# A change to a kernel

A Trainium2 kernel in raw Bass. Each change is traced through the code before it is run; then its result is given, and at the end why.

## The inputs

From the reference program:

~~~python
kernel_name = 'mk_xattn_ffn_d1_seqx_r8_d5d75f'
~~~

The reference program's inputs, by name, type and shape:

~~~text
x: float32 [8, 56, 128]
ctx_1024: float32 [8, 1500, 128]
L0_xattn_Wq: float32 [128, 1024]
L0_xattn_Wk: float32 [128, 1024]
L0_xattn_Wv: float32 [128, 1024]
L0_xattn_Wo: float32 [1024, 128]
L0_ffn_phi_w: float32 [2048, 128]
L0_ffn_phi_b: float32 [2048]
L0_ffn_expert_w: float32 [64, 128, 128]
L0_ffn_expert_b: float32 [64, 128]
~~~

## The kernel

This version passes the check below. Parts that the changes do not touch are left out, as marked.

~~~python
from contextlib import ExitStack
import concourse.bass as bass
from concourse import mybir
F32 = mybir.dt.float32
F32R = mybir.dt.float32r
ALU = mybir.AluOpType
ACT = mybir.ActivationFunctionType
AX = mybir.AxisListType
def xattn_softmoe_kernel(
    nc: bass.Bass,
    x: bass.AP,
    ctx_1024: bass.AP,
# ... lines 13 to 21 left out
):
    B, T, D = x.shape
    M = ctx_1024.shape[1]
    INNER = Wq.shape[1]
    DH = 64
    HEADS = INNER // DH
# ... lines 28 to 35 left out
    PT = 2 * T
    TOK = B * T
    EPS = 1e-5
    SCALE = DH ** -0.5
    N_EXP, _, H = expert_w.shape
    SLOTS = phi_w.shape[0]
    P_SLOT = SLOTS // N_EXP
    NS = SLOTS // 128
    EPT = 128 // P_SLOT
    NQ = TOK // PT
    LC = SLOTS // 512
# ... lines 47 to 54 left out
    with ExitStack() as ctx:
# ... lines 56 to 65 left out
        neghalf = sb("neghalf", [128, NQ])
        x_sb = sb("x_sb", [PT, NQ, D])
# ... lines 68 to 73 left out
        lnbuf = sb("lnbuf", [PT, NQ, 6])
        lnmv = sb("lnmv", [PT, NQ, 2])
        lnvar = sb("lnvar", [PT, NQ])
        lnrs = sb("lnrs", [PT, NQ])
        place = [(nc.sbuf_base + 63) // 64 * 64]
        def at(name, shape, dt, address):
            return nc.alloc_sbuf_tensor_at(name, shape, dt, offset=address)
# ... lines 81 to 85 left out
        def take(name, shape, dt=F32):
            address = place[0]
            place[0] += (nbytes(shape) + 31) // 32 * 32
            return at(name, shape, dt, address), address
# ... lines 90 to 102 left out
        ctx_th0, t0_at = take("ctx_th0", [D, M], F32R)
# ... lines 104 to 110 left out
        wqk, wqk_at = take("wqk", [D, HEADS, D])
# ... lines 112 to 121 left out
        wq_sb = at("wq_sb", [D, INNER], F32, pT_h_at)
        wk_sb = at("wk_sb", [D, INNER], F32, pT_h_at + KB4)
        wqT = at("wqT", [128, HEADS // 2, D], F32, pT_h_at + 2 * KB4)
        wkT = at("wkT", [128, HEADS // 2, D], F32, pT_h_at + 3 * KB4)
        xn = at("xn", [PT, NQ, D], F32, pT_h_at + 4 * KB4)
        wv_sb = at("wv_sb", [D, INNER], F32, pT_h_at + 3 * TILE)
        wo_sb = at("wo_sb", [128, HEADS // 2, D], F32, pT_h_at + 3 * TILE + KB4)
        wvT = at("wvT", [128, HEADS // 2, D], F32, pT_h_at + 3 * TILE + 2 * KB4)
        KB8 = 8192
        phi_sb = at("phi_sb", [128, NS, D], F32, wqk_at)
        x2n = at("x2n", [PT, NQ, D], F32, qk_raw_at)
        b_raw = at("b_raw", [128, BW], F32, qk_raw_at + 2048)
        logit = [at("logit0", [PT, SLOTS], F32, wqk_at), at("logit1", [PT, SLOTS], F32, t0_at + KB8),
                 at("logit2", [PT, SLOTS], F32, n0_at), at("logit3", [PT, SLOTS], F32, pT_h_at + KB8)]
        disp = [at("disp0", [PT, SLOTS], F32, t0_at), at("disp1", [PT, SLOTS], F32, t0_at + 2 * KB8),
                at("disp2", [PT, SLOTS], F32, pT_h_at), at("disp3", [PT, SLOTS], F32, pT_l_at + 2048)]
        comb = logit
        stats_at = [qk_raw_at + 2048, qk_raw_at + 2816, n0_at + KB8, n0_at + KB8 + 768]
        dmax = [at(f"dmax{q}", [PT, N_EXP], F32, stats_at[q]) for q in range(NQ)]
        dsum = [at(f"dsum{q}", [PT, N_EXP], F32, stats_at[q] + 256) for q in range(NQ)]
        cmax = [at(f"cmax{q}", [PT, P_SLOT], F32, stats_at[q] + 512) for q in range(NQ)]
        csum = [at(f"csum{q}", [PT, P_SLOT], F32, stats_at[q] + 640) for q in range(NQ)]
        combT = at("combT", [128, NS, TOK], F32, pT_h_at + 2 * KB8)
        ew = at("ew", [D, N_EXP, H], F32, pT_l_at + 3 * TILE)
        eb = at("eb", [128, NS, H], F32, n1_at)
        xt = at("xt", [128, NS, D], F32, wqk_at)
        xtT = at("xtT", [128, NS, 128], F32, t0_at)
        yt = at("yt", [128, NS, H], F32, t0_at + 2 * KB8)
        y2T = at("y2T", [H, TOK], F32, oT_at)
        out_sb = at("out_sb", [PT, NQ, D], F32, oT_at + 2048)
        xt_st = at("xt_st", [128, NS, 6], F32, rbc_at)
        xt_mv = at("xt_mv", [128, NS, 2], F32, rbc_at + 384)
        xt_var = at("xt_var", [128, NS], F32, rbc_at + 512)
        xt_rs = at("xt_rs", [128, NS], F32, rbc_at + 576)
        xt_nb = at("xt_nb", [128, NS], F32, rbc_at + 640)
        x_in = sem("x_in")
        wq_in = sem("wq_in")
        wk_in = sem("wk_in")
        wvo_in = sem("wvo_in")
        zeroed = sem("zeroed")
        ident_ready = sem("ident_ready")
# ... lines 163 to 200 left out
        eb_in = sem("eb_in")
# ... lines 202 to 213 left out
        logit_act = sem("logit_act")
        dmax_dve = sem("dmax_dve")
        cmax_dve = sem("cmax_dve")
        dsub_pool = sem("dsub_pool")
        csub_dve = sem("csub_dve")
        csub_pool = sem("csub_pool")
# ... lines 220 to 222 left out
        csum_dve = sem("csum_dve")
        drec_dve = sem("drec_dve")
        crec_dve = sem("crec_dve")
        disp_pool = sem("disp_pool")
        comb_pool = sem("comb_pool")
        comb_dve = sem("comb_dve")
        last_dmax = sem("last_dmax")
        last_dsub = sem("last_dsub")
# ... lines 231 to 233 left out
        last_disp = sem("last_disp")
        xt_pe = sem("xt_pe")
        combT_pe = sem("combT_pe")
        combT_act = sem("combT_act")
        clip_dve = sem("clip_dve")
        stat_dve = sem("stat_dve")
        mv_dve = sem("mv_dve")
        var_dve = sem("var_dve")
        rs_pool = sem("rs_pool")
# ... lines 243 to 254 left out
        x_v = x.rearrange("(q b) t d -> (b t) q d", b=2)
        out_v = out.rearrange("(q b) t d -> (b t) q d", b=2)
        S0, S1, S2, T0, T1, ACC, M0, M1 = range(8)
        def bank(k):
            return [scores[:, 0, :], scores[:, 1, :], scores[:, 2, :], turned[:, 0, :],
                    turned[:, 1, :], acc[:, :], misc[:, 0, :], misc[:, 1, :]][k]
        RING = (T0, T1, S1, S2)
        LOGIT_BANKS = ((M0, M1, M0, M1), (M1, M0, M1, M0), (M0, M1, M1, S1), RING)
        SLOT_BANKS = (S0, ACC, M1, M0)
        def blocks4(ap, w=128):
            return ap[:, 0:4 * w].rearrange("p (h c) -> p h c", h=4)
# ... lines 266 to 275 stand in the diff
            sp.dma_start(x_sb[:, :, :], x_v).then_inc(x_in, 16)
            for k in range(KB):
                chunks = slice(CPB * k, CPB * k + CPB)
                sp.dma_start(ctx_raw[:, chunks, :], ctx_v[0][:, chunks, :]).then_inc(ctx0_in[k], 16)
            def load_ctx(b):
                sp.wait_ge(ctxT_pe, KB * b)
                sp.wait_ge(ctx_nat, b)
                sp.dma_start(ctx_raw[:, :, :], ctx_v[b]).then_inc(ctx_in, 16)
            load_ctx(1)
            with sp.Fori(1, PAIRS) as i:
                load_ctx(2 * i)
# ... lines 287 to 294 left out
            eb_v = expert_b.rearrange("(k n) h -> n k h", n=EPT)
            for n in range(EPT):
                sp.dma_start(eb[n * P_SLOT:(n + 1) * P_SLOT, :, :],
                             eb_v[n].partition_broadcast(P_SLOT)).then_inc(eb_in, 16)
            for part, (q0, q1) in enumerate(PARTS):
                sp.wait_ge(out_dve, part + 1)
                sp.dma_start(out_v[:, q0:q1, :], out_sb[:, q0:q1, :]).then_inc(stored, 16)
            sp.wait_ge(stored, 16 * len(PARTS))
        @block.gpsimd
        def _(pool):
            gp = nc.gpsimd
            gp.memset(ident[:, :], 0.0).then_inc(zeroed, 1)
            gp.memset(zero[:, :], 0.0).then_inc(zeroed, 1)
            gp.memset(neghalf[:, :], -0.5).then_inc(zeroed, 1)
            pool.wait_ge(zeroed, 3)
            gp.affine_select(out=ident[:, :], in_=ident[:, :], compare_op=ALU.not_equal,
# ... lines 311 to 313 left out
            gp.tensor_tensor(pick[:, :], ident[:, 0:BR], ident[:, 32:32 + BR], ALU.add).then_inc(pick_ready, 1)
            def split_ctx(b, a, first=False):
# ... lines 316 to 321 left out
                gp.tensor_tensor(ctx_nh[a][:, :, :].rearrange("p j d -> p (j d)"),
                                 ctx_raw[:, :, :].rearrange("p j d -> p (j d)"),
                                 zero[0:CK, :].broadcast_to([CK, NC * D]), ALU.add).then_inc(nat_hi, 1)
                pool.wait_ge(nat_hi, b + 1)
                gp.tensor_tensor(ctx_nl[a][:, :, :], ctx_raw[:, :, :],
                                 ctx_nh[a][:, :, :].bitcast(F32), ALU.subtract).then_inc(ctx_nat, 1)
            def split_qk(i):
                pool.wait_ge(qk_lo, 4 * (i + 1))
                wait(pool, scores_pe, KB * 2 * NT * i)
                gp.tensor_tensor(qk_h[1][:, :, :].rearrange("p h t -> p (h t)"),
                                 qk_raw[:, :, :].rearrange("p h t -> p (h t)"),
                                 zero[:, :].broadcast_to([D, ROWS]), ALU.add).then_inc(qkb_hi, 1)
                pool.wait_ge(qkb_hi, i + 1)
                gp.tensor_tensor(qk_l[1][:, :, :], qk_raw[:, :, :],
                                 qk_h[1][:, :, :].bitcast(F32), ALU.subtract).then_inc(qkb_lo, 1)
# ... lines 337 to 344 left out
            def root(n, q0, q1):
                pool.wait_ge(ln_var, n + 1)
                gp.tensor_tensor(lnrs[:, q0:q1], lnvar[:, q0:q1], neghalf[0:PT, q0:q1],
                                 ALU.pow).then_inc(ln_rs, 1)
            def by_expert(ap):
                return ap[:, :].rearrange("p (n s) -> p n s", n=N_EXP)
            def dispatch_shift(q):
                pool.wait_ge(dmax_dve, q + 1)
                gp.tensor_tensor(by_expert(disp[q]), by_expert(logit[q]),
                                 dmax[q][:, :].unsqueeze(2).broadcast_to([PT, N_EXP, P_SLOT]),
                                 ALU.subtract).then_inc(dsub_pool, 1)
            def dispatch_scale(q):
                pool.wait_ge(drec_dve, q + 1)
                gp.tensor_tensor(by_expert(disp[q]), by_expert(disp[q]),
# ... lines 359 to 365 stand in the diff
                                 ALU.mult).then_inc(comb_pool, 1)
            split_qk(LAST)
            pool.wait_ge(qkb_lo, PAIRS)
            gp.memset(b_raw[:, :], 0.0).then_inc(bias_zero, 1)
            root(1, 0, 2)
            split_ctx(B - 1, 1)
            pool.wait_ge(bias_in, 32)
            gp.tensor_tensor(b_hl[:, :], b_raw[:, :], zero[:, :].broadcast_to([128, BW]),
                             ALU.add).then_inc(bias_hi, 1)
# ... lines 375 to 400 stand in the diff
            tr = nc.tensor.transpose
            def turn_ctx(b, k, m, first=False):
                if first:
                    pe.wait_ge(ctx0_in[k], 16)
                else:
                    pe.wait_ge(ctx_in, 16 * b)
                for c in range(CPB):
                    last = tr(misc[:, m, CK * c:CK * c + CK], ctx_raw[:, CPB * k + c, :], ident[0:CK, 0:CK])
                last.then_inc(ctxT_pe, 1)
            def make_qk(i, r, m):
                for c in range(4):
# ... lines 412 to 428 left out
            turn_weight(wq_sb, 0, S0)
# ... lines 430 to 432 left out
            for q in range(NQ):
                last = tr(bank(ACC)[:, PT * q:PT * q + PT], xn[:, q, :], ident[0:PT, 0:PT])
# ... lines 435 to 443 left out
            head_products(wqT, wkT, 1, ACC)
# ... lines 445 to 483 left out
            def spread_rden(a, grp, m):
                t0, t1 = GROUPS[grp]
                for t in range(t0, t1):
                    last = tr(misc[:, m, 128 * (t - t0):128 * (t - t0) + 128],
                              rden[:, a * NT + t:a * NT + t + 1].broadcast_to([128, 128]), ident[:, :])
# ... lines 489 to 507 left out
            def logits(q, c):
                o = bank(LOGIT_BANKS[q][c])[0:PT, :]
                mm(o, x2nT[:, PT * q:PT * q + PT], phiT[:, 512 * c:512 * c + 512], start=True, stop=False)
                for e in range(512 // BW):
                    row = 512 // BW * c + e
                    last = mm(o[:, BW * e:BW * e + BW], pick[:, row:row + 1].broadcast_to([128, PT]),
                              b_hl[:, :], start=False, stop=(e == 512 // BW - 1))
                last.then_inc(logit_pe, 1)
            def early(a, t, mid):
                b = B - 2 + a
                at_ = (a, t, mid)
                if at_ == (0, 0, True):
                    pe.wait_ge(rbc_act, 2 * b - 1)
                    pe.wait_ge(y_act, 2)
                    turn_y(0, 2, M0)
                if at_ == (0, 0, False):
# ... lines 524 to 526 left out
                if at_ == (0, 1, True):
                    pe.wait_ge(phi_cp, 1)
                    turn_phi(1, M1)
                if at_ == (0, 2, True):
                    pe.wait_ge(rbc_act, 2 * b)
                    turn_phi(2, M0)
                if at_ == (0, 3, True):
                    pe.wait_ge(phi_cp, 3)
                    turn_phi(3, M0)
                if at_ == (0, 4, True):
                    pe.wait_ge(ctxT_lo, KB * (b + 1) + 1)
                    turn_x2n(1, 0, 2, M1)
                if at_ == (0, 5, True):
# ... lines 540 to 545 left out
                if at_ == (0, 6, True):
                    pe.wait_ge(ctxT_lo, KB * (b + 1) + 3)
                    logits(0, 1)
                if at_ == (1, 0, True):
                    pe.wait_ge(y_act, LAST)
                    logits(0, 2)
                if at_ == (1, 0, False):
                    pe.wait_ge(rbc_act, 2 * b - 1)
                    logits(0, 3)
                if at_ == (1, 1, True):
                    pe.wait_ge(logit_act, 3)
                    turn_y(2, LAST, M0)
                if at_ == (1, 2, True):
                    pe.wait_ge(rbc_act, 2 * b)
                    logits(1, 0)
                if at_ == (1, 2, False):
                    pe.wait_ge(x1_dve, 2)
                    logits(1, 1)
                if at_ == (1, 3, True):
                    pe.wait_ge(logit_act, LC + 1)
                    logits(1, 2)
                if at_ == (1, 3, False):
                    pe.wait_ge(logit_act, LC + 2)
                    logits(1, 3)
                if at_ == (1, 4, True):
                    pe.wait_ge(logit_act, LC + 3)
                    turn_x2n(2, 2, LAST, M1)
                if at_ == (1, 5, True):
                    pe.wait_ge(logit_act, 2 * LC)
                    pe.wait_ge(x2nT_act, 2)
                    logits(2, 0)
                if at_ == (1, 5, False):
                    logits(2, 1)
                if at_ == (1, 6, True):
                    pe.wait_ge(logit_act, 2 * LC + 2)
                    logits(2, 2)
            def half(i, a, first=False, last=False):
                b = i * 2 + a
                ending = isinstance(i, int) and i == LAST
                for t in range(NT):
# ... lines 586 to 600 left out
                    if first:
                        if t == 0:
# ... lines 603 to 607 left out
                            turn_weight(wv_sb, 0, ACC)
# ... lines 609 to 612 left out
                        if t == 1:
                            pe.wait_ge(setup_act, 5)
                            turn_weight(wv_sb, 1, ACC)
                            pe.wait_ge(qk_lo, 2)
                            make_qk(0, 3, 1)
                        if t == 2:
                            pe.wait_ge(setup_dve, 6)
                            head_products(wvT, wo_sb, 0, ACC)
                            pe.wait_ge(qk_lo, 3)
                            head_products(wvT, wo_sb, 2, M0)
                            pe.wait_ge(qk_lo, 4)
                            turn_ctx(1, 0, 1)
                        if t == 3:
                            pe.wait_ge(setup_act, 6)
                            head_products(wvT, wo_sb, 1, ACC)
# ... lines 628 to 636 left out
                    elif t >= 4 and last:
                        share = (b, a, 0, range(4 * t - 16, 4 * t - 12))
                    elif t >= 4:
                        share = (b, a, 0, range(3 * t - 12, 3 * t - 9))
                    elif t == 0 and not first:
# ... lines 642 to 656 left out
                    if t == 1 and not first:
                        pe.wait_ge(rden_dve, b * 2)
                        pe.wait_ge(rbc_act, b * 2 - 1)
                        if ending:
                            pe.wait_ge(*((logit_act, LC) if a else (x1_dve, 1)))
                        spread_rden(1 - a, 1, a)
                    if 2 <= t <= 4 and not last and not first:
# ... lines 664 to 666 left out
                        elif k == 1:
                            wait(pe, rbc_act, b * 2)
                        elif a == 0:
# ... lines 670 to 687 left out
                    if t == 6:
# ... lines 689 to 695 left out
                        elif not last:
                            pe.wait_ge(qk_lo, (i + 1) * 4 + 3)
                        else:
                            pe.wait_ge(logit_act, 2 * LC + 1)
# ... lines 700 to 704 left out
            with pe.Fori(1, LAST) as i:
                half(i, 0)
                half(i, 1)
            half(LAST, 0)
            half(LAST, 1, last=True)
            def slots_in(q, r):
                for k in range(4 * r, 4 * r + 4):
                    last = mm(bank(SLOT_BANKS[r])[:, 128 * (k % 4):128 * (k % 4) + 128],
                              disp[q][:, 128 * k:128 * k + 128], x2n[:, q, :],
                              start=(q == 0 and k % 4 == 0), stop=(q == LAST),
                              skip_group_check=True)
# ... lines 716 to 732 stand in the diff
                                  ident[0:PT, 0:PT])
                    last.then_inc(combT_pe, 1)
            G = B * NT
            turn_probs(G - 1, 1, 0)
            turn_probs(G - 1, 1, 1)
            pe.wait_ge(logit_act, 2 * LC + 3)
            pe.wait_ge(rden_dve, 2 * B)
            spread_rden(1, 1, 1)
            turn_probs(G - 1, 1, 2)
            logits(2, 3)
            context_product(B - 1, 1, 1, range(NC))
            pe.wait_ge(oT_dve, 2 * B)
            project(0)
            project(1).then_inc(y_pe, 1)
            pe.wait_ge(disp_pool, 1)
            slots_in(0, 0)
            pe.wait_ge(y_act, PAIRS)
            turn_y(LAST, NQ, M0)
            slots_in(0, 1)
            pe.wait_ge(rbc_act, 2 * B)
            slots_in(0, 2)
            turn_x2n(3, LAST, NQ, M0)
            pe.wait_ge(x2nT_act, 3)
            pe.wait_ge(logit_act, 3 * LC)
# ... lines 757 to 776 stand in the diff
                last.then_inc(xtT_pe, 1)
            def experts(r):
                pe.wait_ge(xtT_act, r + 1)
                for k in range(4 * r, 4 * r + 4):
                    for e in range(EPT):
                        p = slice(P_SLOT * e, P_SLOT * e + P_SLOT)
                        last = mm(bank(SLOT_BANKS[r])[p, 128 * (k % 4):128 * (k % 4) + 128],
                                  xtT[:, k, p], ew[:, EPT * k + e, :], start=True, stop=True)
# ... lines 785 to 790 stand in the diff
                    last = mm(o, yt[:, k, :], combT[:, k, tokens], start=(k == 0), stop=(k == NS - 1))
                if r == 3:
                    last.then_inc(y2_pe, 1)
            def turn_y2(part):
                pe.wait_ge(y2_act, part + 1)
                q0, q1 = PARTS[part]
                for q in range(q0, q1):
                    last = tr(bank(OUT_BANKS[part])[0:PT, D * (q - q0):D * (q - q0) + D],
# ... lines 799 to 827 stand in the diff
            act.dma_start(wk_sb[:, :], Wk).then_inc(wk_in, 16)
            act.dma_start(wv_sb[:, :], Wv).then_inc(wvo_in, 16)
            act.dma_start(wo_sb[:, :, :], Wo.rearrange("(j p) n -> p j n", p=128)).then_inc(wvo_in, 16)
            act.wait_ge(ln_var, 1)
            nc.scalar.activation(lnvar[:, :], lnvar[:, :], ACT.Sqrt).then_inc(ln_std, 1)
            def copy_out(n, dst, k, scale=None):
                act.wait_ge(setup_pe, n)
                if scale:
                    return nc.scalar.mul(dst, blocks4(bank(k)), scale).then_inc(setup_act, 1)
                return nc.scalar.copy(dst, blocks4(bank(k))).then_inc(setup_act, 1)
            def hi_ctx(b, a, k, m):
# ... lines 839 to 863 left out
                act.wait_ge(y_pe, i + 1)
                nc.scalar.copy(yT[:, bass.ds(i * PT, PT)], misc[:, 0, 0:PT]).then_inc(y_act, 1)
            def copy_phi(n, k):
                act.wait_ge(phi_pe, n + 1)
                nc.scalar.copy(phiT[:, 512 * n:512 * n + 512], bank(k)).then_inc(phi_cp, 1)
            def copy_x2nT(n, q0, q1, k):
                act.wait_ge(x2nT_pe, n)
                nc.scalar.copy(x2nT[:, PT * q0:PT * q1], bank(k)[:, 0:PT * (q1 - q0)]).then_inc(x2nT_act, 1)
            def copy_logits(q, c):
                act.wait_ge(logit_pe, LC * q + c + 1)
                nc.scalar.copy(logit[q][:, 512 * c:512 * c + 512],
# ... lines 875 to 881 stand in the diff
                act.wait_ge(dsub_pool, q + 1)
                nc.scalar.activation(disp[q][:, :], disp[q][:, :], ACT.Exp).then_inc(dexp_act, 1)
            def last_dispatch_exp(c):
                cols = slice(512 * c, 512 * c + 512)
# ... lines 886 to 895 stand in the diff
                if at_ == (0, 0, False):
                    copy_phi(0, M1)
                if at_ == (0, 1, True):
                    copy_phi(1, M1)
                if at_ == (0, 2, True):
                    copy_phi(2, M0)
                if at_ == (0, 3, True):
                    copy_phi(3, M0)
                if at_ == (0, 4, True):
                    copy_x2nT(1, 0, 2, M1)
                if at_ == (0, 5, True):
                    copy_logits(0, 0)
                if at_ == (0, 6, True):
                    copy_logits(0, 1)
                if at_ == (1, 0, True):
                    copy_logits(0, 2)
                if at_ == (1, 0, False):
                    copy_logits(0, 3)
                if at_ == (1, 2, True):
# ... lines 915 to 925 stand in the diff
                    copy_logits(2, 0)
                if at_ == (1, 5, False):
                    copy_logits(2, 1)
                if at_ == (1, 6, True):
                    copy_logits(2, 2)
            def half(i, a, first=False, last=False):
                b = i * 2 + a
                ending = isinstance(i, int) and i == LAST
                for t in range(NT):
                    g = b * NT + t
                    u = (a + t) % 2
# ... lines 937 to 945 left out
                    if first:
                        if t == 0:
                            hi_qk(0, 1, 1)
                            copy_out(8, wqk[:, 8:16:2, :], T0, SCALE)
                            copy_out(10, wvT[:, 0:4, :], ACC)
# ... lines 951 to 953 left out
                        if t == 2:
                            copy_out(12, wvo[:, 0:8:2, :], ACC)
                            hi_ctx(1, 1, 0, 1)
                        if t == 3:
                            copy_out(14, wvo[:, 1:8:2, :], ACC)
# ... lines 959 to 980 left out
            copy_out(6, wqk[:, 0:8:2, :], T1, SCALE)
            hi_qk(0, 0, 0)
            half(0, 0, first=True)
            half(0, 1)
            with act.Fori(1, LAST) as i:
                half(i, 0)
                half(i, 1)
            half(LAST, 0)
            half(LAST, 1, last=True)
            G = B * NT
            hi_probs(G - 1, 1, NT - 1, 0)
# ... lines 992 to 1012 stand in the diff
                    nc.scalar.activation(xt[:, k, :], xt[:, k, :], ACT.Tanh, bias=xt_nb[:, k:k + 1],
                                         scale=xt_rs[:, k:k + 1]).then_inc(tanh_act, 1)
            def copy_xtT(r):
                act.wait_ge(xtT_pe, r + 1)
                nc.scalar.copy(xtT[:, 4 * r:4 * r + 4, :], blocks4(bank(RING[r]))).then_inc(xtT_act, 1)
            def copy_y2(part):
                q0, q1 = PARTS[part]
                act.wait_ge(y2_pe, part + 1)
# ... lines 1021 to 1042 stand in the diff
            def layernorm(n, src, q0, q1):
                for q in range(q0, q1):
                    s = v.bn_stats(lnbuf[:, q, :], src[:, q, :])
                s.then_inc(ln_stat, 1)
                dve.wait_ge(ln_stat, n + 1)
                for q in range(q0, q1):
                    s = v.bn_aggr(lnmv[:, q, :], lnbuf[:, q, :])
                s.then_inc(ln_mv, 1)
                dve.wait_ge(ln_mv, n + 1)
                v.tensor_scalar_add(lnvar[:, q0:q1], lnmv[:, q0:q1, 1], EPS).then_inc(ln_var, 1)
                if n == 0:
                    dve.wait_ge(ln_std, 1)
                    v.reciprocal(lnrs[:, :], lnvar[:, :]).then_inc(ln_rs, 1)
            def layernorm_apply(n, src, dst, q0, q1, done):
# ... lines 1057 to 1059 left out
                for q in range(q0, q1):
                    s = v.tensor_scalar(dst[:, q, :], src[:, q, :], lnmv[:, q, 0:1], lnrs[:, q:q + 1],
                                        ALU.subtract, ALU.mult)
                s.then_inc(done, 1)
            dve.wait_ge(x_in, 16)
            layernorm(0, x_sb, 0, NQ)
            layernorm_apply(0, x_sb, xn, 0, NQ, xn_ready)
            def copy_out(n, dst, k, scale=None):
                dve.wait_ge(setup_pe, n)
                if scale:
                    return v.tensor_scalar(dst, blocks4(bank(k)), scale, None, ALU.mult).then_inc(setup_dve, 1)
                return v.tensor_copy(dst, blocks4(bank(k))).then_inc(setup_dve, 1)
            def lo_ctx(b, a, k, m):
                dve.wait_ge(ctxT_hi, KB * b + (k + 1))
                cols = slice(KW * k, KW * k + KW)
                v.tensor_tensor(ctx_tl[a][:, cols], misc[:, m, 0:KW], ctx_th[a][:, cols].bitcast(F32),
                                ALU.subtract).then_inc(ctxT_lo, 1)
            def lo_qk(i, r, m):
# ... lines 1078 to 1080 left out
                v.tensor_tensor(qk_l[0][:, hs, :], both[:, 0], qk_h[0][:, hs, :].bitcast(F32),
                                ALU.subtract).then_inc(qk_lo, 1)
# ... lines 1083 to 1090 left out
            def lo_probs(g, u, t, k):
                dve.wait_ge(pT_hi, KB * g + (k + 1))
                dst = slice(CPB * k, CPB * k + CPB)
                v.tensor_tensor(pT_l[0:CK, t, dst, :],
                                turned[0:CK, (KB * u + k) % 2, :].rearrange("p (c r) -> p c r", c=CPB),
                                pT_h[0:CK, t, dst, :].bitcast(F32), ALU.subtract).then_inc(pT_lo, 1)
# ... lines 1097 to 1101 left out
            def normalise(n, a, grp):
# ... lines 1103 to 1106 left out
                v.tensor_tensor(oT_cols[:, a, 128 * t0:128 * t1], acc[:, 0:w], rbc[:, 0:w],
                                ALU.mult).then_inc(oT_dve, 1)
# ... lines 1109 to 1112 left out
                                ALU.add).then_inc(x1_dve, 1)
                dve.wait_ge(x1_dve, n)
                layernorm(n, x_sb, q0, q1)
            def by_expert(ap):
                return ap.rearrange("p (n s) -> p n s", s=P_SLOT)
            def by_slot(ap):
                return ap.rearrange("p (n s) -> p s n", s=P_SLOT)
            def dispatch_max(q):
                dve.wait_ge(logit_act, LC * (q + 1))
                v.tensor_reduce(dmax[q][:, :], by_expert(logit[q][:, :]), AX.X, ALU.max).then_inc(dmax_dve, 1)
            def combine_max(q):
                dve.wait_ge(logit_act, LC * (q + 1))
# ... lines 1125 to 1132 stand in the diff
            def dispatch_sum(q):
                dve.wait_ge(dexp_act, q + 1)
                v.tensor_reduce(dsum[q][:, :], by_expert(disp[q][:, :]), AX.X, ALU.add).then_inc(dsum_dve, 1)
                dve.wait_ge(dsum_dve, q + 1)
                v.reciprocal(dsum[q][:, :], dsum[q][:, :]).then_inc(drec_dve, 1)
# ... lines 1138 to 1144 stand in the diff
                cols, experts = slice(512 * c, 512 * c + 512), slice(EPB * c, EPB * c + EPB)
                return (by_expert(logit[LAST][:, cols]), by_expert(disp[LAST][:, cols]),
                        dmax[LAST][:, experts], dsum[LAST][:, experts])
            def last_shift(c):
                lg, dp, mx, _ = last_part(c)
                dve.wait_ge(logit_act, LC * LAST + c + 1)
                v.tensor_reduce(mx, lg, AX.X, ALU.max).then_inc(last_dmax, 1)
                dve.wait_ge(last_dmax, c + 1)
                v.tensor_tensor(dp, lg, mx.unsqueeze(2).broadcast_to([PT, EPB, P_SLOT]),
                                ALU.subtract).then_inc(last_dsub, 1)
            def last_scale(c):
                _, dp, _, sm = last_part(c)
                dve.wait_ge(last_dexp, c + 1)
                v.tensor_reduce(sm, dp, AX.X, ALU.add).then_inc(last_dsum, 1)
                dve.wait_ge(last_dsum, c + 1)
                v.reciprocal(sm, sm).then_inc(last_drec, 1)
                dve.wait_ge(last_drec, c + 1)
                v.tensor_tensor(dp, dp, sm.unsqueeze(2).broadcast_to([PT, EPB, P_SLOT]),
                                ALU.mult).then_inc(last_disp, 1)
            def early(a, t):
                if (a, t) == (0, 1):
                    residual(1, 0, 2, M0)
                if (a, t) == (0, 2):
                    layernorm_apply(1, x_sb, x2n, 0, 2, x2n_dve)
                if (a, t) == (1, 1):
# ... lines 1170 to 1182 stand in the diff
                b = i * 2 + a
                ending = isinstance(i, int) and i == LAST
                for t in range(NT):
                    g = b * NT + t
                    u = (a + t) % 2
                    row_max(g, u)
                    if not (first and t == 0):
                        lo_probs(g - 1, 1 - u, (t - 1) % NT, 0)
                    if a == 0 and t == 0 and not first:
                        lo_qk(i, 3, 1)
                    if a == 1 and t == 1 and not last:
# ... lines 1194 to 1203 left out
                    if first:
# ... lines 1205 to 1208 left out
                        if t == 1:
                            copy_out(11, wvT[:, 4:8, :], ACC)
                            lo_qk(0, 3, 1)
                        if t == 2:
                            copy_out(13, wvo[:, 8:16:2, :], M0)
# ... lines 1214 to 1226 left out
            copy_out(1, wqT[:, 0:4, :], S0)
            lo_ctx(0, 0, 0, 1)
            dve.wait_ge(setup_pe, 3)
            v.tensor_copy(xnT[:, :], bank(ACC)[:, 0:TOK]).then_inc(setup_dve, 1)
# ... lines 1231 to 1233 left out
            copy_out(7, wqk[:, 1:8:2, :], ACC, SCALE)
            lo_qk(0, 0, 0)
            half(0, 0, first=True)
            half(0, 1)
            with dve.Fori(1, LAST) as i:
                half(i, 0)
                half(i, 1)
            half(LAST, 0)
            half(LAST, 1, last=True)
            G = B * NT
            invert(G, 1, 1)
            lo_probs(G - 1, 1, NT - 1, 0)
            lo_probs(G - 1, 1, NT - 1, 1)
# ... lines 1247 to 1260 stand in the diff
                v.tensor_scalar(xt[:, ks, :], blocks4(bank(SLOT_BANKS[r])), -33000.0, 65000.0,
                                ALU.max, ALU.min).then_inc(clip_dve, 1)
                dve.wait_ge(clip_dve, r + 1)
                for k in range(4 * r, 4 * r + 4):
                    s = v.bn_stats(xt_st[:, k, :], xt[:, k, :])
                s.then_inc(stat_dve, 1)
                dve.wait_ge(stat_dve, r + 1)
                for k in range(4 * r, 4 * r + 4):
                    s = v.bn_aggr(xt_mv[:, k, :], xt_st[:, k, :])
                s.then_inc(mv_dve, 1)
                dve.wait_ge(mv_dve, r + 1)
                v.tensor_scalar_add(xt_var[:, ks], xt_mv[:, ks, 1], EPS).then_inc(var_dve, 1)
            def slot_bias(r):
                ks = slice(4 * r, 4 * r + 4)
                dve.wait_ge(rs_pool, r + 1)
                v.scalar_tensor_tensor(xt_nb[:, ks], xt_mv[:, ks, 0], -1.0, xt_rs[:, ks],
                                       ALU.mult, ALU.mult).then_inc(nb_dve, 1)
            def add_expert_bias(r):
# ... lines 1279 to 1312 stand in the diff
            for part, (q0, q1) in enumerate(PARTS):
                dve.wait_ge(y2turn_pe, part + 1)
                v.tensor_tensor(out_sb[:, q0:q1, :], x_sb[:, q0:q1, :],
                                bank(OUT_BANKS[part])[0:PT, 0:D * (q1 - q0)].rearrange("p (q d) -> p q d", d=D),
                                ALU.add).then_inc(out_dve, 1)
_INS = ['x', 'ctx_1024', 'L0_xattn_Wq', 'L0_xattn_Wk', 'L0_xattn_Wv', 'L0_xattn_Wo',
        'L0_ffn_phi_w', 'L0_ffn_phi_b', 'L0_ffn_expert_w', 'L0_ffn_expert_b']
_OUTS = [((8, 56, 128), 'float32')]
def kernel(**inputs):
    import numpy as _np
    import concourse.bacc as _bacc
# ... lines 1324 to 1338 left out
~~~

## The check

Each version is built for the chip and then run in the instruction-level simulator with its race detector on. The run must end, and the outputs must be finite and agree with the reference within bounds. A version can fail by a data race, a semaphore race, a deadlock, NaN or inf, wrong values, a read of memory that it has not written, or a refusal by the build. The simulator fills memory that was never written with NaN and refuses most reads of bytes that still belong to an earlier tile.

## Change 1, to the kernel above

~~~diff
--- before.py
+++ after.py
@@ -266,10 +266,9 @@
         def rounds_of_qk(t):
             return min(4, -(-(-(-128 * (t + 1) // T)) // 4))
         LAST = PAIRS - 1
-        COMB_ORDER = (0, 1, LAST, 2)
         HALF = SLOTS // 2
-        OUT_BANKS = (M0, S0, ACC)
-        PARTS = ((0, LAST - 1), (LAST, NQ), (LAST - 1, LAST))
+        OUT_BANKS = (M0, S0)
+        PARTS = ((0, LAST), (LAST, NQ))
         block = ctx.enter_context(nc.Block())
         @block.sync
         def _(sp):
@@ -359,7 +358,7 @@
                                  dsum[q][:, :].unsqueeze(2).broadcast_to([PT, N_EXP, P_SLOT]),
                                  ALU.mult).then_inc(disp_pool, 1)
             def combine_scale(q, end=SLOTS):
-                pool.wait_ge(crec_dve, COMB_ORDER.index(q) + 1)
+                pool.wait_ge(crec_dve, q + 1)
                 part = comb[q][:, 0:end].rearrange("p (n s) -> p n s", s=P_SLOT)
                 gp.tensor_tensor(part, part,
                                  csum[q][:, :].unsqueeze(1).broadcast_to([PT, end // P_SLOT, P_SLOT]),
@@ -375,26 +374,35 @@
             pool.wait_ge(bias_hi, 1)
             gp.tensor_tensor(b_hl[32:64, :], b_raw[32:64, :], b_hl[32:64, :].bitcast(F32),
                              ALU.subtract).then_inc(bias_lo, 1)
+            def combine_shift(q):
+                pool.wait_ge(cmax_dve, q + 1)
+                if q == LAST:
+                    pool.wait_ge(last_dsub, LC)
+                gp.tensor_tensor(by_expert(comb[q]), by_expert(logit[q]),
+                                 cmax[q][:, :].unsqueeze(1).broadcast_to([PT, N_EXP, P_SLOT]),
+                                 ALU.subtract).then_inc(csub_pool, 1)
+            def slot_root(r):
+                pool.wait_ge(var_dve, r + 1)
+                gp.tensor_tensor(xt_rs[:, 4 * r:4 * r + 4], xt_var[:, 4 * r:4 * r + 4], neghalf[:, 0:4],
+                                 ALU.pow).then_inc(rs_pool, 1)
             dispatch_shift(0)
             root(2, 2, LAST)
             dispatch_scale(0)
+            combine_scale(0)
             dispatch_shift(1)
-            combine_scale(0)
             dispatch_scale(1)
+            dispatch_shift(2)
             root(3, LAST, NQ)
-            dispatch_shift(2)
+            combine_shift(2)
+            dispatch_scale(2)
             combine_scale(1)
-            dispatch_scale(2)
-            pool.wait_ge(cmax_dve, 3)
-            gp.tensor_tensor(by_expert(comb[2]), by_expert(logit[2]),
-                             cmax[2][:, :].unsqueeze(1).broadcast_to([PT, N_EXP, P_SLOT]),
-                             ALU.subtract).then_inc(csub_pool, 1)
-            for r in range(4):
-                pool.wait_ge(var_dve, r + 1)
-                gp.tensor_tensor(xt_rs[:, 4 * r:4 * r + 4], xt_var[:, 4 * r:4 * r + 4], neghalf[:, 0:4],
-                                 ALU.pow).then_inc(rs_pool, 1)
-            combine_scale(LAST)
+            slot_root(0)
+            combine_shift(LAST)
+            slot_root(1)
             combine_scale(2, HALF)
+            slot_root(2)
+            slot_root(3)
+            combine_scale(LAST, HALF)
         @block.tensor
         def _(pe):
             mm = nc.tensor.matmul
@@ -716,17 +724,16 @@
                 if q == LAST:
                     last.then_inc(xt_pe, 1)
             def turn_comb(q):
-                pe.wait_ge(comb_pool, COMB_ORDER.index(q) + 1)
+                pe.wait_ge(comb_pool, q + 1)
                 for r in range(4):
-                    n = 4 * COMB_ORDER.index(q) + r
-                    if q == 2 and r == 2:
-                        pe.wait_ge(comb_dve, 1)
+                    if q >= 2 and r == 2:
+                        pe.wait_ge(comb_dve, q - 1)
                     if q == 0:
                         pe.wait_ge(logit_act, 3 * LC + r + 1)
-                    elif q == LAST:
+                    elif (q == 2 and r < 2) or (q == 3 and r >= 2):
                         pe.wait_ge(xtT_act, r + 1)
                     else:
-                        pe.wait_ge(combT_act, n - 3)
+                        pe.wait_ge(combT_act, 4 * q + r - 3)
                     for c in range(4):
                         k = 4 * r + c
                         last = tr(bank(RING[r])[:, PT * c:PT * c + PT], comb[q][:, 128 * k:128 * k + 128],
@@ -757,20 +764,22 @@
             for c in range(LC):
                 logits(3, c)
             slots_in(0, 3)
-            turn_comb(0)
             pe.wait_ge(disp_pool, 2)
             for r in range(4):
                 slots_in(1, r)
             pe.wait_ge(disp_pool, 3)
-            for r in range(3):
+            for r in range(2):
                 slots_in(2, r)
                 pe.wait_ge(last_disp, r + 1)
                 slots_in(3, r)
-                if r == 1:
-                    turn_comb(1)
+            turn_comb(0)
+            turn_comb(1)
+            slots_in(2, 2)
             slots_in(2, 3)
+            pe.wait_ge(last_disp, 3)
+            slots_in(3, 2)
             def turn_xt(r):
-                pe.wait_ge(combT_act, 4 + r + 1)
+                pe.wait_ge(combT_act, (4 if r < 2 else 8) + r + 1)
                 pe.wait_ge(tanh_act, 4 * r + 4)
                 for c in range(4):
                     last = tr(bank(RING[r])[:, 128 * c:128 * c + 128], xt[:, 4 * r + c, :], ident[:, :])
@@ -785,6 +794,8 @@
                 last.then_inc(yt_pe, 1)
             def combine(part, r):
                 pe.wait_ge(yt_dve, max(r, part) + 1)
+                if part == 0:
+                    pe.wait_ge(combT_act, 8 + r + 1)
                 tokens = slice(PT * PARTS[part][0], PT * PARTS[part][1])
                 o = bank(SLOT_BANKS[part])[:, 0:tokens.stop - tokens.start]
                 for k in range(4 * r, 4 * r + 4):
@@ -799,29 +810,28 @@
                               y2T[:, PT * q:PT * q + PT], ident[:, :])
                 last.then_inc(y2turn_pe, 1)
             pe.wait_ge(ew_in, 16)
-            for r in range(4):
-                turn_xt(r)
-                if r == 0:
-                    pe.wait_ge(last_disp, 4)
-                    slots_in(3, 3)
-                if r >= 2:
-                    combine(0, r - 2)
-                experts(r)
+            turn_xt(0)
+            pe.wait_ge(last_disp, 4)
+            slots_in(3, 3)
+            experts(0)
+            turn_xt(1)
+            experts(1)
+            turn_comb(2)
+            turn_xt(2)
+            combine(0, 0)
+            experts(2)
+            turn_xt(3)
+            combine(0, 1)
+            experts(3)
             turn_comb(LAST)
             combine(0, 2)
             combine(0, 3)
-            turn_comb(2)
             for r in range(4):
-                pe.wait_ge(combT_act, 8 + r + 1)
+                pe.wait_ge(combT_act, 12 + r + 1)
                 combine(1, r)
                 if r == 1:
                     turn_y2(0)
-            for r in range(4):
-                pe.wait_ge(combT_act, 12 + r + 1)
-                combine(2, r)
-                if r == 1:
-                    turn_y2(1)
-            turn_y2(2)
+            turn_y2(1)
         @block.scalar
         def _(act):
             act.dma_start(wq_sb[:, :], Wq).then_inc(wq_in, 16)
@@ -875,7 +885,7 @@
                                bank(LOGIT_BANKS[q][c])[0:PT, :]).then_inc(logit_act, 1)
             def copy_combT(q):
                 for r in range(4):
-                    act.wait_ge(combT_pe, 4 * COMB_ORDER.index(q) + r + 1)
+                    act.wait_ge(combT_pe, 4 * q + r + 1)
                     nc.scalar.copy(combT[:, 4 * r:4 * r + 4, PT * q:PT * q + PT],
                                    blocks4(bank(RING[r]), PT)).then_inc(combT_act, 1)
             def dispatch_exp(q):
@@ -886,10 +896,10 @@
                 act.wait_ge(last_dsub, c + 1)
                 nc.scalar.activation(disp[LAST][:, cols], disp[LAST][:, cols], ACT.Exp).then_inc(last_dexp, 1)
             def combine_exp(q):
-                if q == 2:
-                    act.wait_ge(csub_pool, 1)
+                if q >= 2:
+                    act.wait_ge(csub_pool, q - 1)
                 else:
-                    act.wait_ge(csub_dve, min(q, 2) + 1)
+                    act.wait_ge(csub_dve, q + 1)
                 nc.scalar.activation(comb[q][:, :], comb[q][:, :], ACT.Exp).then_inc(cexp_act, 1)
             def early(a, t, mid):
                 at_ = (a, t, mid)
@@ -915,11 +925,13 @@
                     copy_logits(1, 0)
                 if at_ == (1, 2, False):
                     copy_logits(1, 1)
+                    dispatch_exp(0)
                 if at_ == (1, 3, True):
                     copy_logits(1, 2)
                 if at_ == (1, 3, False):
                     copy_logits(1, 3)
-                    dispatch_exp(0)
+                if at_ == (1, 4, False):
+                    combine_exp(0)
                 if at_ == (1, 4, True):
                     copy_x2nT(2, 2, LAST, M1)
                 if at_ == (1, 5, True):
@@ -992,21 +1004,23 @@
             hi_probs(G - 1, 1, NT - 1, 1)
             copy_rbc(2 * B, 1, 1)
             hi_probs(G - 1, 1, NT - 1, 2)
-            combine_exp(0)
             copy_logits(2, 3)
             dispatch_exp(1)
+            combine_exp(1)
             copy_y(LAST)
-            combine_exp(1)
+            dispatch_exp(2)
             copy_x2nT(3, LAST, NQ, M0)
             copy_logits(3, 0)
             copy_logits(3, 1)
-            dispatch_exp(2)
             copy_logits(3, 2)
             last_dispatch_exp(0)
             copy_logits(3, 3)
             last_dispatch_exp(1)
+            combine_exp(2)
+            last_dispatch_exp(2)
+            last_dispatch_exp(3)
             copy_combT(0)
-            last_dispatch_exp(2)
+            copy_combT(1)
             def tanh_slots(r):
                 act.wait_ge(nb_dve, r + 1)
                 for k in range(4 * r, 4 * r + 4):
@@ -1021,22 +1035,18 @@
                 nc.scalar.copy(y2T[:, PT * q0:PT * q1],
                                bank(SLOT_BANKS[part])[:, 0:PT * (q1 - q0)]).then_inc(y2_act, 1)
             tanh_slots(0)
-            last_dispatch_exp(3)
-            copy_combT(1)
-            combine_exp(2)
             copy_xtT(0)
+            combine_exp(LAST)
             tanh_slots(1)
-            combine_exp(LAST)
             copy_xtT(1)
+            copy_combT(2)
             tanh_slots(2)
             copy_xtT(2)
             tanh_slots(3)
             copy_xtT(3)
             copy_combT(LAST)
             copy_y2(0)
-            copy_combT(2)
             copy_y2(1)
-            copy_y2(2)
         @block.vector
         def _(dve):
             v = nc.vector
@@ -1125,8 +1135,7 @@
                 v.tensor_reduce(cmax[q][:, :], by_slot(logit[q][:, :]), AX.X, ALU.max).then_inc(cmax_dve, 1)
             def combine_shift(q):
                 dve.wait_ge(cmax_dve, q + 1)
-                if q < LAST:
-                    dve.wait_ge(dsub_pool, q + 1)
+                dve.wait_ge(dsub_pool, q + 1)
                 v.tensor_tensor(by_expert(comb[q][:, :]), by_expert(logit[q][:, :]),
                                 cmax[q][:, :].unsqueeze(1).broadcast_to([PT, N_EXP, P_SLOT]),
                                 ALU.subtract).then_inc(csub_dve, 1)
@@ -1138,7 +1147,7 @@
             def combine_sum(q):
                 dve.wait_ge(cexp_act, q + 1)
                 v.tensor_reduce(csum[q][:, :], by_slot(comb[q][:, :]), AX.X, ALU.add).then_inc(csum_dve, 1)
-                dve.wait_ge(csum_dve, COMB_ORDER.index(q) + 1)
+                dve.wait_ge(csum_dve, q + 1)
                 v.reciprocal(csum[q][:, :], csum[q][:, :]).then_inc(crec_dve, 1)
             EPB = N_EXP // LC
             def last_part(c):
@@ -1170,13 +1179,14 @@
                     dispatch_max(0)
                 if (a, t) == (1, 2):
                     residual(2, 2, LAST, M0)
+                    combine_max(0)
                 if (a, t) == (1, 3):
                     layernorm_apply(2, x_sb, x2n, 2, LAST, x2n_dve)
-                    combine_max(0)
+                    dispatch_sum(0)
                 if (a, t) == (1, 4):
                     combine_shift(0)
                 if (a, t) == (1, 5):
-                    dispatch_sum(0)
+                    combine_sum(0)
                 if (a, t) == (1, 6):
                     dispatch_max(1)
             def half(i, a, first=False, last=False):
@@ -1247,14 +1257,14 @@
             normalise(2 * B - 1, 1, 0)
             lo_probs(G - 1, 1, NT - 1, 2)
             combine_max(1)
-            combine_sum(0)
             combine_shift(1)
+            dispatch_sum(1)
             normalise(2 * B, 1, 1)
-            dispatch_sum(1)
             dispatch_max(2)
+            combine_max(2)
             residual(3, LAST, NQ, M0)
             layernorm_apply(3, x_sb, x2n, LAST, NQ, x2n_dve)
-            combine_sum(1)
+            dispatch_sum(2)
             def slot_stats(r):
                 ks = slice(4 * r, 4 * r + 4)
                 dve.wait_ge(xt_pe, r + 1)
@@ -1279,34 +1289,35 @@
                 dve.wait_ge(yt_pe, r + 1)
                 v.tensor_tensor(yt[:, 4 * r:4 * r + 4, :], blocks4(bank(SLOT_BANKS[r])),
                                 eb[:, 4 * r:4 * r + 4, :], ALU.add).then_inc(yt_dve, 1)
+            def combine_scale_upper(q):
+                dve.wait_ge(crec_dve, q + 1)
+                upper = by_expert(comb[q][:, HALF:])
+                v.tensor_tensor(upper, upper, csum[q][:, :].unsqueeze(1).broadcast_to([PT, N_EXP // 2, P_SLOT]),
+                                ALU.mult).then_inc(comb_dve, 1)
             last_shift(0)
             last_shift(1)
-            dispatch_sum(2)
+            combine_sum(1)
             last_scale(0)
-            combine_max(2)
             last_shift(2)
             last_scale(1)
+            last_shift(3)
             slot_stats(0)
-            last_shift(3)
+            combine_max(LAST)
             slot_bias(0)
             last_scale(2)
             last_scale(3)
             slot_stats(1)
-            combine_max(LAST)
+            combine_sum(2)
             slot_bias(1)
+            combine_scale_upper(2)
             slot_stats(2)
-            combine_shift(LAST)
+            dve.wait_ge(eb_in, 16 * EPT)
+            add_expert_bias(0)
             slot_stats(3)
             slot_bias(2)
-            dve.wait_ge(eb_in, 16 * EPT)
-            add_expert_bias(0)
             combine_sum(LAST)
             slot_bias(3)
-            combine_sum(2)
-            dve.wait_ge(crec_dve, NQ)
-            v.tensor_tensor(by_expert(comb[2][:, HALF:]), by_expert(comb[2][:, HALF:]),
-                            csum[2][:, :].unsqueeze(1).broadcast_to([PT, N_EXP // 2, P_SLOT]),
-                            ALU.mult).then_inc(comb_dve, 1)
+            combine_scale_upper(LAST)
             add_expert_bias(1)
             add_expert_bias(2)
             add_expert_bias(3)
~~~

### Trace

1. Inventory of the diff, in order.
- Constants: `COMB_ORDER` goes; `OUT_BANKS` becomes (M0, S0); `PARTS` becomes ((0,3),(3,4)).
- Pool: `combine_scale` waits `q + 1`; new `combine_shift(q)` for q = 2 and 3; `slot_root` is split out; the tail is reordered, with `combine_scale(LAST, HALF)` last.
- PE: `turn_comb` gets new waits (`comb_pool`, `comb_dve`, `xtT_act`, `combT_act`). `turn_comb(0)` moves from before `slots_in(1, r)` to after the loop that issues `slots_in(3, 0)` and `slots_in(3, 1)`. `turn_comb(1)` follows it. `turn_xt`, `combine` and the tail change.
- ACT: `copy_combT` counts, `combine_exp`, the place of `dispatch_exp(0)`/`combine_exp(0)`, the tail order, two `copy_y2`.
- DVE: `combine_shift` loses its q < LAST test, `combine_sum` waits `q + 1`, `combine_scale_upper` is new, the early and tail orders change.

2. Sizes. LC = SLOTS // 512, and the banks lists have four entries per q, so LC = 4, SLOTS = 2048, NS = 16. T = 56, PT = 112, TOK = 448, NQ = 4, LAST = 3. Each `logit`/`comb`/`disp` tile is 2048 × 4 = 8192 bytes per partition. `xt` is 16 × 128 × 4 = 8192 bytes.

3. PARTS. Part 0 covers tokens 0:336, a 336-column output in S0, which fits 512. Part 1 covers 112 columns in ACC. `turn_y2(0)` writes 384 columns of M0; M0 last held experts(3), and `combine(0, 3)` waits `yt_dve` 4 before it. `turn_y2(1)` writes S0, and `turn_y2(0)` has already waited `y2_act` 1, after which S0 has been copied out. `combine(1, 0)` waits `yt_dve` 2, so ACC is free of experts(1). These banks are in order.

4. Counts of `combT_act`. ACT copies q = 0, 1, 2, 3, so q, r gives the value 4q + r + 1.
- `turn_comb(1)`, r = 0: wait 1, q 0 r 0 copied.
- `turn_xt(0)`: wait 5, q 1 r 0 copied. `turn_xt(2)`: wait 11, q 2 r 2 copied.
- `turn_comb(2)`, r = 0: `xtT_act` 1; r = 2: `combT_act` 7, q 1 r 2 copied.
- `turn_comb(3)`, r = 0: wait 9, q 2 r 0; r = 3: `xtT_act` 4.
- `combine(0, 0)`: wait 9, and all of q 0 and q 1 precede it.
Every ring bank is released by its last reader. `comb_dve` is 1 for q = 2 and 2 for q = 3, matching the two `combine_scale_upper` calls.

5. Could the new order deadlock? Early part: DVE `combine_max(0)` at (1,2), `dispatch_sum(0)` at (1,3) needs `dexp_act` 1, which ACT issues at (1,2), needing `dsub_pool` 1 from `dmax_dve` 1 at (1,1). `combine_shift(0)` at (1,4) feeds `combine_exp(0)`, which feeds `combine_sum(0)` at (1,5), then Pool `combine_scale(0)`, then `dispatch_shift(1)` on `dmax_dve` 2 from (1,6). No back edge.
Middle: ACT `dispatch_exp(1)` and `combine_exp(1)` need `dsub_pool` 2 and `csub_dve` 2, both before DVE `dispatch_sum(1)`. `normalise(2 * B)` then frees `project`, `y_pe` and `copy_y(LAST)`. `dispatch_exp(2)` needs `dsub_pool` 3, which Pool issues before `root(3)`.
Late: `slot_stats(0)` needs `xt_pe` 1, hence `disp_pool` 3 and `last_disp` 1; neither waits on `slot_stats`. `slot_bias(1)` needs `slot_root(1)`, behind Pool `combine_shift(LAST)` on `cmax_dve` 4 and `last_dsub` 4, both earlier on DVE. `slot_bias(2)` sits behind `combine_scale(2, HALF)` on `crec_dve` 3, from `combine_sum(2)` earlier. `combine_sum(LAST)` needs `cexp_act` 4, which ACT issues after `copy_xtT(0)`, needing only `nb_dve` 1. No cycle on the printed lines.

6. Upper and lower halves of `comb[3]`: Pool scales columns 0:1024 and DVE 1024:2048, both after `crec_dve` 4. Disjoint. `csub_pool` is raised twice, 1 for q = 2 and 2 for q = 3, matching `q - 1`. For q = 3 the in-place shift waits `last_dsub` 4, so all DVE reads of `logit[3]` by `last_shift` are done. `last_scale` touches `disp[3]` only.

7. Aliases against the moved `turn_comb(0)`. `logit[0]` is `at("logit0", ..., wqk_at)`, `comb = logit`, and `xt = at("xt", [128, NS, D], F32, wqk_at)`. So `comb[0]` and `xt` are the same 8192 bytes on partitions 0 to 111. Who orders the first write of `xt` after the last read of `comb[0]`?
The write is in `slot_stats(r)`: `dve.wait_ge(xt_pe, r + 1)`, then `v.tensor_scalar(xt[:, ks, :], ...)`. The body is fully printed, and this is its only wait before the write. For r = 0 it writes `xt[:, 0:4, :]`, bytes 0:2048, which is `comb[0][:, 0:512]`.

8. Before the change, PE issued `turn_comb(0)` ahead of every `slots_in(3, r)`. The Trainium skill's TensorE page says matmuls complete in program order, so `xt_pe` 1 implied that all sixteen transposes of `comb[0]` had finished. That order carried the release.
After the change, the loop runs slots_in(2,0), slots_in(3,0) with `xt_pe` = 1, slots_in(2,1), slots_in(3,1) with `xt_pe` = 2, and only then `turn_comb(0)`, which reads `comb[0][:, 128 * k:...]` for k = 0 to 15. So `xt_pe` 1 and 2 now fire before any of those reads.

9. Does another DVE wait cover it? Ahead of `slot_stats(0)`, from `last_shift(0)` on, DVE waits on `logit_act` up to 16, `last_dexp` up to 2, `cexp_act` 2 and its own semaphores. `last_dexp` comes from ACT ahead of `copy_combT(0)`. None of these follows `combT_pe` or `combT_act`. In the other direction `turn_comb(0)` waits `comb_pool` 1 and `logit_act` 13 to 16, nothing from `slot_stats`. The two accesses are unordered both ways.
Nor does timing help. Between `xt_pe` 1 and the transposes PE must still wait `last_disp` 2, from `last_scale(1)`, which precedes `slot_stats(0)` on DVE. The clip and the transposes then run at about the same moment. `slot_stats(1)` (bytes 2048:4096, on `xt_pe` 2) has the same gap. `slot_stats(2)` waits `xt_pe` 3, after both turns, and is covered.

10. Other aliases, briefly. `xtT` lies on `disp[0]`, whose last PE read precedes `turn_xt`. `yt` lies on `disp[1]`, read before experts(0). `combT` starts at pT_h + 16 KB, past `disp[2]` and `logit[3]`. The printed lines give no further conflict there.

11. Weighing. Banks, counts and progress hold. The unordered pair is the DVE write of `xt[:, 0:4, :]` against the PE read of `comb[0]`, present on every schedule because no semaphore path joins them. Overwritten combine weights could also give wrong values, but the race detector meets the unordered access first. The forecast is a data race in SBUF at `slot_stats(0)` against `turn_comb(0)`.

Verdict before the run: it fails with a data race (chance of passing: 4 in 100).

### Result

The version failed with a data race.

~~~text
RaceCondition: Single-core race (core 0)
WRITE(xt_113) without proper synchronization with prior op READ(logit0_86) which is PE instruction #2213, but this WRITE is only synchronized with PE instructions through #2204.
Prior Instruction I-2626 :  PE Matmult wait:S[logit_act]>=13 out=[dt.float32@turned_set:[[1024, 128], [1, 112]]] in=[dt.float32@ident_set:[[128, 112], [1, 112]], dt.float32@logit0_86_set:[[2048, 112], [1, 128]]] start_tensor_calc=True stop_tensor_calc=True is_transpose=True tile_size=(128, 128) tile_position=(0, 0) 
Current Instruction I-4750 : DVE TensorScalarPtr wait:S[xt_pe]>=1 out=[dt.float32@xt_113_set:[[2048, 128], [1, 512]]] in=[dt.float32@scores_set:[[1536, 128], [1, 512]], -33000, 65000] op0=AluOpType.max reverse0=False op1=AluOpType.min reverse1=False apply_transpose=False is_tensor_scalar_addr=False is_scalar_tensor_tensor=False is_tensor_tensor_scan=False negate_second_output=False  update:S[clip_dve]++1
~~~

## Trying a fix

Step 8 found this: the WRITE of `xt_113` after `xt_pe>=1` covers PE only through #2204, while the transpose reading `logit0_86` is #2213. Four-block groups match `xt[:, ks, :]`, so `slot_stats(r)` needs `combT_pe` at r + 1; this also mends r = 1 and keeps the new PE order.

~~~diff
--- before.py
+++ after.py
@@ -1269,4 +1269,5 @@
                 ks = slice(4 * r, 4 * r + 4)
                 dve.wait_ge(xt_pe, r + 1)
+                dve.wait_ge(combT_pe, r + 1)
                 v.tensor_scalar(xt[:, ks, :], blocks4(bank(SLOT_BANKS[r])), -33000.0, 65000.0,
                                 ALU.max, ALU.min).then_inc(clip_dve, 1)
~~~

`combT_pe` reaches r + 1 when the transposes of `comb[0][:, 512 * r:512 * r + 512]` finish, exactly the bytes that `slot_stats(r)` overwrites. `turn_comb(0)` needs `last_disp` 2, `comb_pool` 1 and `logit_act` 16 at most, all produced without any `slot_stats`, so no cycle appears. The printed later counts and aliases hold; the remaining risk is a second fault behind the first, in left-out lines or in the reordered tail. Chance of passing: 88 in 100.

The patched version passed the check.

The run confirms that `combT_pe` at r + 1 closes the reported race and that the added wait closes no cycle in the simulator; the patched version was not run on a chip. The patch cures the fault by real ordering. The numbers #2204 and #2213, which the try credits to step 8, come from the message; step 8 found only the missing order. It gives up the overlap of the clip in `slot_stats(0)` with the first transposes of `turn_comb(0)`. At r = 2 and 3 the wait adds nothing, and r = 1 was not tested alone.

## Why change 1 failed

The rule, from the message and the code: a write needs a wait that covers another engine's earlier read of the same bytes. Before the change the order of the PE queue protected `comb[0]`, because matmuls complete in program order (the Trainium skill's TensorE page) and `xt_pe` came after its reads. In the failing version a chip has no order between the `xt` write and the `comb[0]` reads either: clipped slot values could replace combine weights before PE reads them (not run).

The trace in hindsight. Steps 7 to 9 decided it, and their argument about order holds; the remark in step 9 that the clip and the transposes run at about the same moment rests on no measurement, and the race does not need it. Step 6 is false where it says that `last_scale` touches `disp[3]` only: it also writes `dsum[3]`, which is a separate tensor from `logit[3]`. Step 5 is right that `combine_sum(LAST)` stands behind `copy_xtT(0)`, and false where it adds "needing only `nb_dve` 1": `copy_xtT(0)` waits `xtT_pe` 1, and `turn_xt(0)` behind it waits `combT_act` 5 and `tanh_act` 4, after PE has waited `ew_in` 16; `combine_exp(LAST)` also waits `csub_pool` 2. Those waits close no cycle on the printed lines. The same gap at `slot_stats(1)`, which step 9 names, is not in the message; the patched version closes it with `combT_pe` 2. That version ran to the end, which settles the deadlock doubt for this instruction order in the simulator.

To carry over. When a change moves a reader past an instruction whose semaphore releases a buffer, list every tensor that overlaps the bytes read and recheck that the next writer's waits still cover the read, directly or through a chain of waits.
